# A change to a kernel

A Trainium2 kernel in raw Bass. Each change is traced through the code before it is run; then its result is given, and at the end why.

## The inputs

The reference program's inputs, by name, type and shape:

~~~text
x: float32 [64, 32, 512]
itok_Bx16_0_63: int32 [64, 16]
itok_B_207_1644: int32 [64]
itok_B_0_7: int32 [64]
itok_B_0_23: int32 [64]
itok_B_4_50: int32 [64]
L0_cond_Wq: float32 [4096, 512]
L0_cond_Wk: float32 [1024, 512]
L0_cond_Wv: float32 [1024, 512]
L0_cond_Wo: float32 [512, 4096]
L0_cond_q_norm_w: float32 [128]
L0_cond_k_norm_w: float32 [128]
L0_cond_k_cache: float32 [64, 32, 8, 128]
L0_cond_v_cache: float32 [64, 32, 8, 128]
L1_cond_W: float32 [512, 512]
L1_cond_Wr: float32 [8, 512]
L1_cond_A: float32 [8, 16, 512]
L1_cond_B: float32 [8, 512, 16]
L2_cond_W: float32 [512, 512]
L2_cond_b: float32 [512]
L2_cond_lora_As: float32 [32, 512, 16]
L2_cond_lora_Bs: float32 [32, 16, 512]
L3_cond_A: float32 [64, 512, 16]
L3_cond_B: float32 [64, 16, 512]
~~~

## The kernel

This version passes the check below. Parts that the changes do not touch are left out, as marked.

~~~python
from contextlib import ExitStack
import numpy as np
import concourse.bass as bass
from concourse import mybir
from concourse.alu_op_type import AluOpType as ALU
ACT = mybir.ActivationFunctionType
AX = mybir.AxisListType
F32 = mybir.dt.float32
F32R = mybir.dt.float32r
I32 = mybir.dt.int32
U32 = mybir.dt.uint32
P = 128
B, S, D = 64, 32, 512
DC = D // P
TOK = B * S
TB = P // S
NT = TOK // P
HQ, HK, HD = 32, 8, 128
REP = HQ // HK
NPP, PSIZE, PAGES = 16, 32, 64
L = NPP * PSIZE
KEYS = L + S
KC = L // P
ROWS = REP * S
QUARTER = 4
SLICE = 512
NQ, NK, NV = HQ * HD // SLICE, HK * HD // SLICE, HK * HD // SLICE
NSL = NQ + NK + NV
HS = SLICE // HD
SLOTS = NPP + 2
O_BYTES = 2 * HK * ROWS * 4
WO_EARLY = 24
HI_EARLY = 20
SPLIT_FROM = 6
HALF = HD // 2
# ... lines 36 to 43 left out
ER = E * R1
LOWS = TB * R2
CH = 8
# ... lines 47 to 51 left out
def at_least(engine, sem, value):
    if not (isinstance(value, int) and value <= 0):
        engine.wait_ge(sem, value)
# ... lines 55 to 58 left out
def decoder(nc, x_t, x_rows, w_qkv, wo_t, q_norm_w, k_norm_w, inv_freq, k_pages, v_rows, block_table, seqlens,
            lang, slot2, slot3, w1_t, wr_a_t, b1_rows, w2_t, bias2, a2_rows, b2_rows, b3_rows, a3_rows, out):
    with ExitStack() as whole:
        def sem(name):
            return whole.enter_context(nc.semaphore(name))
        ident = whole.enter_context(nc.sbuf_tensor("ident", [P, P], F32))
        wo_start = nc.sbuf_base
        wo_early = whole.enter_context(nc.sbuf_tensor("wo_early", [P, WO_EARLY, D], F32))
# ... lines 67 to 71 left out
        q_dram = nc.dram_tensor("q_spill", (B, HD, HQ * S), F32, kind="Internal").ap()
        k_dram = nc.dram_tensor("k_spill", (B, HD, HK * S), F32, kind="Internal").ap()
        v_dram = nc.dram_tensor("v_spill", (TOK, HK * HD), F32, kind="Internal").ap()
        o_dram = nc.dram_tensor("o_spill", (B, HD, HQ * S), F32, kind="Internal").ap()
        with nc.Block() as block, ExitStack() as ctx:
            def sb(name, shape, dt=F32):
                return ctx.enter_context(nc.sbuf_tensor(name, shape, dt))
# ... lines 79 to 94 left out
            def load_keys(sp, b, par):
                sp.dma_start(k_t[:, par, NPP].rearrange("p g n -> p (g n)"),
                             k_dram[bass.ds(b, 1)].rearrange("b d n -> (b d) n")).then_inc(qk_in[par], 16)
# ... lines 98 to 100 left out
                for i in range(NPP):
                    sp.dma_start(k_t[:, par, i].rearrange("p g n -> p (g n)"),
                                 k_pages[bass.ds(page[i], 1)].rearrange("b d n -> (b d) n")).then_inc(qk_in[par], 16)
            def load_queries(sp, b, par):
                sp.dma_start(q_t[:, par].rearrange("p g n -> p (g n)"),
                             q_dram[bass.ds(b, 1)].rearrange("b d n -> (b d) n")).then_inc(qk_in[par], 16)
            def name_values(b, par):
                nc.gpsimd.tensor_add(v_row[:, par], page_row[:, bass.ds(b * KC, KC)],
                                     in_page_i[:, :].broadcast_to([P, KC])).then_inc(v_named, 1)
            def gather_values(pool, par, c):
                pool.indirect_dma_start(
                    out=v_c[:, par, c], out_offset=None, in_=v_rows[:, :],
                    in_offset=bass.IndirectOffsetOnAxis(ap=v_row[:, par, c:c + 1], axis=0)).then_inc(v_in[par], 16)
            raw = nc.alloc_sbuf_tensor_at("raw", [P, 2, TB * CH * S], F32, offset=q_start)
            place = [k_start]
            def after(name, shape, halves=""):
                at, n = place[0], int(np.prod(shape[1:])) * 4
# ... lines 118 to 139 left out
            def load_chunk(sp, t, c):
                src = o_dram[bass.ds(t * TB, TB), :, c * CH * S:(c + 1) * CH * S]
# ... lines 142 to 148 left out
            def split_lower(dve, t, c):
                dve.wait_ge(o_hi_done, t * NCH + c + 1)
                nc.vector.tensor_tensor(o_lo[:, c % 2].rearrange("p h (b s) -> p b h s", s=S),
                                        raw[:, c % 2].rearrange("p (b h s) -> p b h s", b=TB, s=S),
                                        o_hi[:, c % 2].bitcast(F32).rearrange("p h (b s) -> p b h s", s=S),
                                        ALU.subtract).then_inc(o_split, 1)
            def load_x(sp, t):
                sp.dma_start(x1[:, :], x_rows[bass.ds(t * P, P), :]).then_inc(x_rows_in, 16)
# ... lines 157 to 168 left out
            projected, copied = project(nc, block, sem, ident, *tables, q_t, k_t, v_c, v_named, wo_early, wo_start, stored, loads, x_t, w_qkv, q_norm_w, k_norm_w,
                    inv_freq, block_table, seqlens, q_dram, k_dram, v_dram)
            own_summed = attend(nc, block, sem, projected, copied, ident, *tables, q_t, k_t, v_c, qk_in, v_in, v_named, wo_early, wo_in, lo_early, hi_early,
# ... lines 172 to 175 left out
            finish(nc, block, sem, own_summed, ident, wo_early, wo_in, lo_early, hi_early, early_split, o_stored, buffers, q_start, early_bytes,
                   raw_in, x_rows_in, w_small_in, load_chunk, load_x, load_weights, split_upper, split_lower, lang, slot2, slot3, a2_rows, b2_rows, b3_rows, a3_rows, out)
def project(nc, block, sem, ident, seq_f, pages, page_row, in_page_i, key_index, q_t, k_t, v_c, v_named, wo_early, wo_start, stored, loads,
# ... lines 179 to 181 left out
    KIND = ["q" if i < NQ else "k" if i < NQ + NK else "v" for i in ORDER]
    TILES = NSL * NT
    GROUPS = NT // QUARTER
    QKS = (NQ + NK) * NT
    assert KIND[0] == KIND[-1] == "v" and "v" not in KIND[1:-1]
    with ExitStack() as ctx:
        def sb(name, shape, dt=F32):
            return ctx.enter_context(nc.sbuf_tensor(name, shape, dt))
# ... lines 190 to 224 left out
        normed = sb("normed", [P, 2, HS, HD])
# ... lines 226 to 231 left out
        flip = [ctx.enter_context(nc.psum_tensor(f"flip{i}", [P, SLICE], F32)) for i in range(2)]
# ... lines 233 to 259 left out
        mm_done = sem("mm_done")
# ... lines 261 to 291 left out
        def _(sp):
# ... lines 293 to 307 left out
            def first_batch(par):
                if par == 0:
                    for i in range(2):
                        sp.wait_ge(stored[i], 16 * (NSL - 1) * GROUPS // 2)
# ... lines 312 to 314 left out
                    split_wait(sp, NSL - 1)
# ... lines 316 to 321 left out
            def store(s, g):
                buf, i = stage[:, g % 2], ORDER[s]
                last = (s * GROUPS + g + 1) * QUARTER
                if KIND[s] == "v":
                    sp.wait_ge(staged_v, v_before(last))
                    at = (i - NQ - NK) * SLICE
# ... lines 328 to 330 left out
                else:
                    sp.wait_ge(staged_qk, qk_before(last))
                    to, at = (q_dram, i * HS * S) if KIND[s] == "q" else (k_dram, (i - NQ) * HS * S)
                    dst = to[g * QUARTER * TB:(g + 1) * QUARTER * TB, :, at:at + HS * S]
                    sp.dma_start(dst.rearrange("b d n -> d b n"),
                                 buf.rearrange("p (b n) -> p b n", n=HS * S)).then_inc(stored[g % 2], 16)
            for s in range(NSL):
                follow_weights(s)
                for g in range(GROUPS):
                    store(s, g)
                    if s == NSL - 1 and g < 2:
                        first_batch(g)
        @block.gpsimd
        def _(pool):
            nc.gpsimd.memset(ident[:, :], 0.0).then_inc(ident_done, 1)
            pool.wait_ge(ident_done, 1)
            nc.gpsimd.affine_select(out=ident[:, :], in_=ident[:, :], compare_op=ALU.not_equal, fill=1.0,
# ... lines 348 to 353 left out
            nc.gpsimd.iota(key_i[:, :], [[1, L]], base=0, channel_multiplier=0).then_inc(iota_done, 1)
# ... lines 355 to 359 left out
            def split(s, c):
                par = s % 2
                if c == 0:
                    w_landed(pool, s)
                    at_least(pool, mm_done, NT * (s - 1))
# ... lines 365 to 368 left out
            def table(to, trig, w, done):
                nc.gpsimd.tensor_mul(to, trig[:, :, :], w.unsqueeze(1).broadcast_to([P, NT, HALF])).then_inc(done, 1)
            def key_table(k):
# ... lines 372 to 375 left out
                to, trig, w = ((straight["k"][:, :, 0:HALF], cos, norm_k[:, 0:HALF]),
                               (cos, cos, norm_k[:, HALF:HD]),
                               (crossed["k"][:, :, 0:HALF], sin, minus_norm[:, 1]),
                               (sin, sin, norm_k[:, 0:HALF]))[k]
                table(to, trig, w, tables_k)
# ... lines 381 to 386 left out
            table(crossed["q"][:, :, HALF:HD], sin, norm_q[:, 0:HALF], crossed_q_done)
# ... lines 388 to 390 left out
            def cross(n):
# ... lines 392 to 395 left out
                at_least(pool, roped_done, m - 1)
                cr = crossed[kind(n)]
                for lo, hi in ((0, HALF), (HALF, 0)):
                    last = nc.gpsimd.tensor_mul(
                        part_c[:, i, :, lo:lo + HALF], normed[:, i, :, hi:hi + HALF],
                        cr[:, t, lo:lo + HALF].unsqueeze(1).broadcast_to([P, HS, HALF]))
                last.then_inc(crossed_done, 1)
            for n in range(NT, TILES + 2):
# ... lines 404 to 406 left out
                if t in (3, 6, 9, 12) and s < NSL:
                    split(s, t // 3 - 1)
            pool.wait_ge(roped_done, QKS)
            for i in range(2):
                pool.wait_ge(stored[i], 16 * (NSL - 1) * GROUPS // 2)
# ... lines 412 to 414 left out
            for par in range(2):
                for c in range(KC):
                    gather_values(pool, par, c)
        @block.scalar
        def _(act):
            def upper(k):
# ... lines 421 to 425 left out
                nc.scalar.activation(x_hi[:, :, cols], x_raw[:, q % 2, :, raw], ACT.Copy).then_inc(x_hi_done, 1)
# ... lines 427 to 429 left out
            def wait_stage(n):
                if n % QUARTER == 0:
                    g = group_of(n)
                    at_least(act, stored[g % 2], 16 * (g // 2))
# ... lines 434 to 436 left out
            def stage_turned(n):
                act.wait_ge(flipped, qk_before(n) + 1)
                wait_stage(n)
                nc.scalar.activation(stage_of(n).rearrange("p (b h s) -> p b h s", h=HS, s=S),
                                     flip[n % 2][:, :].rearrange("p (h b s) -> p b h s", h=HS, s=S), ACT.Copy)\
                    .then_inc(staged_qk, 1)
            def stage_values(n):
                act.wait_ge(mm_done, n + 1)
                wait_stage(n)
                nc.scalar.activation(stage_of(n), acc_of(n)[:, :], ACT.Copy).then_inc(staged_v, 1)
            def drain(n):
                m, i = qk_before(n), n % 2
                act.wait_ge(summed, m + 1)
                nc.scalar.activation(rms[:, i], sumsq[:, i], ACT.Sqrt, bias=eps[:, 0:1], scale=1.0 / HD)\
                    .then_inc(rooted, 1)
                act.wait_ge(rstd_done, m + 1)
                at_least(act, roped_done, m - 1)
                for h in range(HS):
                    last = nc.scalar.activation(normed[:, i, h], acc_of(n)[:, h * HD:(h + 1) * HD], ACT.Copy,
                                                scale=rstd[:, i, h:h + 1])
                last.then_inc(drained, 1)
            def square(n):
                act.wait_ge(mm_done, n + 1)
                nc.scalar.activation(squares[:, n % 2], acc_of(n)[:, :].rearrange("p (h d) -> p h d", d=HD),
                                     ACT.Square).then_inc(squared, 1)
            upper(0)
            for c in range(DC):
                act.wait_ge(w_first[c], 16)
                nc.scalar.activation(w_hi[:, 0, c], w_raw[:, 0, c], ACT.Copy).then_inc(w_hi_done, 1)
# ... lines 466 to 481 left out
        def _(dve):
# ... lines 483 to 487 left out
            def lower(k):
                cols, q, raw = piece(k)
                dve.wait_ge(x_hi_done, k + 1)
                nc.vector.tensor_tensor(x_lo[:, :, cols], x_raw[:, q % 2, :, raw], x_hi[:, :, cols].bitcast(F32),
                                        ALU.subtract).then_inc(x_split, 1)
            nc.vector.memset(eps[:, :], RMS_EPS)
            lower(0)
            for c in (0, 2):
                dve.wait_ge(w_hi_done, c + 1)
                nc.vector.tensor_tensor(w_lo[:, 0, c], w_raw[:, 0, c], w_hi[:, 0, c].bitcast(F32), ALU.subtract)\
# ... lines 498 to 504 left out
            for i in range(TB):
                q = slice(PSIZE * i, PSIZE * (i + 1))
                last = nc.vector.tensor_scalar(pos[q, :], seq_f[q, i::TB], in_page[q, 0:1], None, ALU.add)
            link(last)
            link(nc.vector.tensor_tensor(angle, pos.unsqueeze(2).broadcast_to([P, NT, HALF]),
                                         freq.unsqueeze(1).broadcast_to([P, NT, HALF]), ALU.mult))
            link(nc.vector.tensor_scalar(turns, angle, 1.0 / TWO_PI, ROUND, ALU.mult, ALU.add))
            lower(4)
            link(nc.vector.tensor_scalar(turns, turns, ROUND, None, ALU.subtract))
            link(nc.vector.scalar_tensor_tensor(out=reduced, in0=turns, scalar=-TWO_PI_HI, in1=angle,
                                                op0=ALU.mult, op1=ALU.add))
            link(nc.vector.scalar_tensor_tensor(out=reduced, in0=turns, scalar=-TWO_PI_LO, in1=reduced,
                                                op0=ALU.mult, op1=ALU.add))
# ... lines 518 to 520 left out
            link(nc.vector.tensor_scalar(turns, reduced, TWO_PI / 4, -TWO_PI, ALU.is_gt, ALU.mult))
# ... lines 522 to 525 left out
            for i, norm in enumerate((norm_q, norm_k)):
                nc.vector.tensor_scalar(minus_norm[:, i], norm[:, HALF:HD], -1.0, None, ALU.mult).then_inc(minus_done, 1)
            for i in range(TB):
                q = slice(PSIZE * i, PSIZE * (i + 1))
                nc.vector.tensor_scalar(page_row[q, :].rearrange("p (b c) -> p b c", c=KC),
                                        pages[q, :].rearrange("p (b c i) -> p b c i", c=KC, i=TB)[:, :, :, i],
                                        float(PSIZE), None, ALU.mult)
# ... lines 533 to 535 left out
            for half in (slice(0, HALF), slice(HALF, HD)):
                nc.vector.tensor_tensor(straight["q"][:, :, half], cos, norm_q[:, half].unsqueeze(1).broadcast_to([P, NT, HALF]),
                                        ALU.mult).then_inc(straight_q_done, 1)
            dve.wait_ge(straight_q_done, 2)
            def go_straight(n):
# ... lines 541 to 543 left out
                at_least(dve, roped_done, m)
                dve.wait_ge(drained, m + 1)
                nc.vector.tensor_tensor(part_s[:, :, :], normed[:, i],
                                        straight[kind(n)][:, t].unsqueeze(1).broadcast_to([P, HS, HD]),
                                        ALU.mult).then_inc(straight_done, 1)
# ... lines 549 to 552 left out
            def add(n):
# ... lines 554 to 556 left out
                at_least(dve, flipped, m - 1)
# ... lines 558 to 572 left out
        def _(pe):
            pe.wait_ge(ident_done, 2)
            def first_tile():
                toks, bank = slice(0, P), acc_of(0)[:, :]
                pe.wait_ge(x_hi_done, 1)
                for c in range(DC):
                    pe.wait_ge(w_hi_done, c + 1)
                    pe.matmul(bank, x_hi[:, c, toks], w_hi[:, 0, c], start=c == 0, stop=False)
                pe.wait_ge(x_split, 1)
                for c in range(DC):
                    pe.matmul(bank, x_lo[:, c, toks], w_hi[:, 0, c], start=False, stop=False)
                pe.wait_ge(first_split, DC)
                for c in range(DC):
                    last = pe.matmul(bank, x_hi[:, c, toks], w_lo[:, 0, c], start=False, stop=c == DC - 1)
                last.then_inc(mm_done, 1)
            def multiply(n):
# ... lines 589 to 597 left out
                bank, toks = acc_of(n)[:, :], slice(t * P, (t + 1) * P)
                for c in range(DC):
                    pe.matmul(bank, x_hi[:, c, toks], w_hi[:, s % 2, c], start=c == 0, stop=False)
                    pe.matmul(bank, x_hi[:, c, toks], w_lo[:, s % 2, c], start=False, stop=False)
                    last = pe.matmul(bank, x_lo[:, c, toks], w_hi[:, s % 2, c], start=False, stop=c == DC - 1)
                last.then_inc(mm_done, 1)
            def turn(n):
                m, i = qk_before(n), n % 2
                pe.wait_ge(roped_done, m + 1)
                at_least(pe, staged_qk, m - 1)
                for h in range(HS):
                    last = pe.transpose(flip[i][:, h * P:(h + 1) * P], roped[:, i, h], ident[:, :])
                last.then_inc(flipped, 1)
            first_tile()
            for n in range(1, TILES):
                multiply(n)
                if is_qk(n - 3):
                    turn(n - 3)
        return mm_done, staged_v
def attend(nc, block, sem, projected, copied, ident, seq_f, pages, page_row, in_page_i, key_index, q_t, k_t, v_c, qk_in, v_in, v_named, wo_early,
           wo_in, lo_early, hi_early, hi_early_done, early_split, stored, o_stored, loads, load_chunk, load_first, load_late, split_upper,
           split_lower, wo_t, v_dram, o_dram):
    UNITS = 2 * HK
    PAIRS = B // 2
    BANK = 512
    CUT = 9
    LOW = 2
    QUAD = P // S
# ... lines 626 to 644 stand in the diff
        pt_a = [ps(f"pt_a{i}", [P, BANK]) for i in range(2)]
# ... lines 646 to 657 stand in the diff
        masked_in = sem("mask_built")
        masked = sem("masked")
        weighed = sem("weighed")
        inverted = sem("inverted")
        normed = sem("weights_normed")
        turned = sem("weights_turned")
        pt_a_out = sem("pt_a_out")
        pt_b_out = sem("pt_b_out")
        summed = sem("values_summed")
        own_summed = sem("own_values_summed")
        o_out = sem("o_out")
        QK_DMAS = 2 + NPP
        WO_WITH = [range(0, 0), range(0, 2 * HS, HS), range(2 * HS, 4 * HS, HS), range(4 * HS, WO_EARLY, HS)]
        def over_pairs(engine, emit, tail):
            for p in range(PAIRS):
                emit(p, p == 0)
            tail(PAIRS)
# ... lines 675 to 685 stand in the diff
                             o_t[:, par].rearrange("p g n -> p (g n)")).then_inc(o_stored[par], 16)
            def emit(p):
# ... lines 688 to 710 stand in the diff
            for par in range(2):
                sp.wait_ge(o_stored[par], 16 * TB // 2)
            for c in range(2):
                load_chunk(sp, 0, c)
            store(B - 2, 0)
            load_first(sp)
            sp.wait_ge(summed, (B - 1) * HK)
            store(B - 1, 1)
# ... lines 719 to 726 stand in the diff
                pool.wait_ge(hi_early_done, h + 1)
                nc.gpsimd.tensor_sub(lo_early[:, h], wo_early[:, h], hi_early[:, h].bitcast(F32)).then_inc(early_split, 1)
            def emit(p):
                for par in range(2):
                    b = p * 2 + par
                    pool.wait_ge(summed, (b - 1) * HK)
                    name_values(b, par)
                    pool.wait_ge(v_named, b + 1)
                    for c in range(KC):
                        at_least(pool, summed, (b - 1) * HK + c)
                        gather_values(pool, par, c)
                    if SPLIT_FROM <= b < SPLIT_FROM + HI_EARLY:
                        split_weights(b - SPLIT_FROM)
            for p in range(1, PAIRS):
                emit(p)
        @block.scalar
        def _(act):
# ... lines 744 to 757 stand in the diff
                                     o_banks[quad % 2][:, :], ACT.Copy).then_inc(o_out, 1)
# ... lines 759 to 764 stand in the diff
                        o_evacuate(n // QUAD - 2)
                    act.wait_ge(masked, n + 1)
                    nc.scalar.activation(probs[:, j % SLOTS_P], probs[:, j % SLOTS_P], ACT.Exp, scale=-1.0,
                                         bias=neg_max[:, j % 2:j % 2 + 1],
                                         accum_out=row_sum[:, j % 2:j % 2 + 1]).then_inc(weighed, 1)
            def tail(p):
                n = p * UNITS
                pt_evacuate(n - 3, (n - 3) % 2)
                o_evacuate(n // QUAD - 2)
# ... lines 774 to 777 left out
                o_evacuate(n // QUAD - 1)
            over_pairs(act, emit, tail)
        @block.vector
        def _(dve):
            def pt_evacuate(n, i):
                dve.wait_ge(turned, n + 1)
                at_least(dve, summed, n - 1)
                nc.vector.tensor_copy(p_t[:, i, 0:LOW].rearrange("p c n -> p (c n)"), pt_a[i][:, 0:LOW * ROWS])\
                    .then_inc(pt_a_out, 1)
# ... lines 787 to 798 stand in the diff
                    nc.vector.memset(mask[:, :, L:KEYS], 0.0).then_inc(own_unmasked, 1)
                    dve.wait_ge(own_unmasked, 1)
                for j in range(UNITS):
                    n = p * UNITS + j
                    par, g, i = j // HK, j % HK, j % 2
                    if g == 0:
                        b = p * 2 + par
                        nc.vector.tensor_scalar(mask[:, par, 0:L], key_index[:, :], seq_f[:, bass.ds(b, 1)], NEG,
                                                ALU.is_ge, ALU.mult).then_inc(masked_in, 1)
                        dve.wait_ge(masked_in, b + 1)
                    at_least(dve, turned, n - SLOTS_P + 1)
                    dve.wait_ge(scored, n + 1)
                    nc.vector.tensor_tensor_reduce(out=probs[:, j % SLOTS_P], in0=s_run, in1=mask[:, par], scale=-SCALE,
                                                   scalar=3.0e38, op0=ALU.add, op1=ALU.min,
                                                   accum_out=neg_max[:, i:i + 1]).then_inc(masked, 1)
                    if n >= LAG:
                        pt_evacuate(n - LAG, (n - LAG) % 2)
# ... lines 816 to 828 stand in the diff
                    split_lower(dve, 0, c)
            over_pairs(dve, emit, tail)
        @block.tensor
        def _(pe):
            def score(n, p, j):
                par, g = j // HK, j % HK
                if g == 0:
                    pe.wait_ge(qk_in[par], 16 * QK_DMAS * (p + 1))
                at_least(pe, masked, n)
                if n == 0:
                    pe.wait_ge(copied, NV * NT - 2)
                for columns, slots in ((slice(BANK - CUT * PSIZE, BANK), slice(0, CUT)),
                                       (slice(BANK, BANK - CUT * PSIZE + KEYS), slice(CUT, NPP + 1))):
                    last = pe.matmul(s_bank[:, columns].rearrange("p (s t) -> p s t", t=PSIZE), q_t[:, par, g],
                                     k_t[:, par, slots, g], start=True, stop=True)
                last.then_inc(scored, 1)
            def weigh_values(n):
                par, g, i = n // HK % 2, n % HK, n % 2
                if g == 0:
                    pe.wait_ge(v_in[par], 16 * KC * (n // UNITS + 1))
                if n % QUAD == 0:
                    at_least(pe, o_out, n // QUAD - 1)
                pe.wait_ge(pt_a_out, n + 1)
                for c in range(KC):
                    if c == LOW:
                        pe.wait_ge(pt_b_out, n + 1)
                    last = pe.matmul(o_of(n), v_c[:, par, c, g * HD:(g + 1) * HD], p_t[:, i, c], start=n % QUAD == 0 and c == 0, stop=False)
                last.then_inc(summed, 1)
# ... lines 857 to 904 stand in the diff
           raw_in, x_rows_in, w_small_in, load_chunk, load_x, load_weights, split_upper, split_lower, lang, slot2, slot3, a2_rows, b2_rows, b3_rows, a3_rows, out):
    GATE_STEPS = 10
    assert R2 == R3
    with ExitStack() as ctx:
        def sb(name, shape, dt=F32):
            return ctx.enter_context(nc.sbuf_tensor(name, shape, dt))
        def ps(name, shape):
            return ctx.enter_context(nc.psum_tensor(name, shape, F32))
        raw, wo_late, lo_late, w1, w1_lo, o_hi, o_lo, o_split, wr_a, b1, b1_lo, bias, x1, up2, up2_lo, down2 = buffers
# ... lines 914 to 958 left out
        turn = ps("turn", [P, D])
# ... lines 960 to 963 left out
        own_set, expert_set, lang_set = sem("own_set"), sem("expert_set"), sem("lang_set")
# ... lines 965 to 983 left out
        def of_heads(early, late, h0, h1):
            return early[:, h0:h1] if h1 <= WO_EARLY else late[:, h0 - WO_EARLY:h1 - WO_EARLY]
# ... lines 986 to 996 left out
        def _(sp):
            def follow_chunk(t, c):
                at_least(sp, o_split, t * NCH + c - 1)
                load_chunk(sp, t, c)
            def gather(t, i, wait):
                rows_d, rows_u = (a2_rows, b3_rows)[i], (b2_rows, a3_rows)[i]
                down, up = (down2, down3)[i], ups[i][0]
                _, slot = nc.values_load_multi_w_load_instructions(
                    slots[0:1, bass.ds(t, 1), i].rearrange("o t a -> o (t a)"), engines=[mybir.EngineType.SP],
# ... lines 1006 to 1008 left out
                for a in range(TB):
                    sp.dma_start(down[:, a].rearrange("p c r -> p (c r)"),
                                 rows_d[bass.ds(slot[a], 1)].rearrange("s p n -> (s p) n")).then_inc(down_in[i], 16)
                    for first in (0, LOWS):
                        sp.dma_start(up[first + R2 * a:first + R2 * (a + 1), :],
                                     rows_u[bass.ds(slot[a], 1)].rearrange("s r n -> (s r) n")).then_inc(up_in[i], 16)
            def store(t):
                sp.wait_ge(x4_done, t + 1)
                sp.dma_start(out[bass.ds(t * P, P), :], x[:, :]).then_inc(out_stored, 16)
# ... lines 1018 to 1026 left out
            for par in range(2):
                sp.wait_ge(o_stored[par], 16 * (B // 2))
            for c in range(NCH - 1):
                follow_chunk(1, c)
            def follow(t, ahead):
                follow_chunk(t + 1, NCH - 1)
                if ahead:
# ... lines 1034 to 1036 left out
                if ahead:
                    follow_chunk(t + 2, 1)
                gather(t + 1, 0, True)
                if ahead:
                    follow_chunk(t + 2, 2)
                store(t)
                gather(t + 1, 1, True)
            with sp.Fori(0, NT - 2) as t:
                follow(t, True)
            follow(NT - 2, False)
            store(NT - 1)
# ... lines 1048 to 1054 stand in the diff
            pool.wait_ge(own_set, 2)
            for own, scale in ((own2, LORA_SCALING), (own3, 1.0)):
                for a in range(TB):
                    nc.gpsimd.memset(own[S * a:S * (a + 1), a, :], scale).then_inc(own_set, 1)
            pool.wait_ge(own_set, 2 + 2 * TB)
            for k in POOL_PIECES:
                pool.wait_ge(wo_hi_done, k - FIRST_PIECE + 1)
                low_half, whole_piece, high_half = wo_lower(k)
                nc.gpsimd.tensor_sub(low_half, whole_piece, high_half).then_inc(wo_split_pool, 1)
# ... lines 1064 to 1077 left out
            with pool.Fori(0, NT) as t:
# ... lines 1079 to 1082 left out
        def _(act):
            def upper(t, c):
                at_least(act, chunk_done, t * NCH + c - 1)
                split_upper(act, t, c)
            def x_turn_out(t, layer):
                act.wait_ge(x_turned, t * LAYERS + layer + 1)
                nc.scalar.activation(x_t[:, :, :].rearrange("p c n -> p (c n)"), turn[:, :], ACT.Copy).then_inc(xt_out, 1)
                if layer < 2:
                    nc.scalar.activation(xt_hi[:, :, :].rearrange("p c n -> p (c n)"), turn[:, :], ACT.Copy).then_inc(xt_hi_done, 1)
            def low_turn_out(t, layer):
                n = 2 * low_width(layer)
                act.wait_ge(low_turned, t * LAYERS + layer + 1)
                nc.scalar.activation(low_t[:, :, :].rearrange("p i n -> p (i n)")[:, 0:n], turn[:, 0:n], ACT.Copy)\
                    .then_inc(low_out, 1)
            def upper_up(t, i):
                up, up_hi, _ = ups[i]
                act.wait_ge(up_in[i], (t + 1) * 16 * 2 * TB)
                nc.scalar.activation(up_hi[:, :], up[:, :], ACT.Copy).then_inc(up_hi_done[i], 1)
            def chain(t, ahead, beyond):
# ... lines 1102 to 1107 left out
                if ahead:
                    upper(t + 1, 2)
                x_turn_out(t, 1)
                if ahead:
# ... lines 1112 to 1120 left out
            for k in PIECES:
# ... lines 1122 to 1124 left out
                nc.scalar.activation(hi_late[:, h0:h0 + WO_PIECE], wo_raw(k), ACT.Copy).then_inc(wo_hi_done, 1)
# ... lines 1126 to 1128 left out
            for par in range(2):
                act.wait_ge(o_stored[par], 16 * (B // 2))
            nc.scalar.activation(w1_hi[:, :, :], w1[:, :, :], ACT.Copy).then_inc(w_hi_done, 1)
            nc.scalar.activation(b1_hi[:, :], b1[:, :], ACT.Copy).then_inc(w_hi_done, 1)
            nc.scalar.activation(w2_hi[:, :, :], w2[:, :, :], ACT.Copy).then_inc(w_hi_done, 1)
            upper(1, 0)
            upper(1, 1)
            with act.Fori(0, NT - 2) as t:
# ... lines 1137 to 1140 left out
        def _(dve):
            def lower(t, c):
                split_lower(dve, t, c)
            def lower_x(t, layer):
                dve.wait_ge(xt_hi_done, t * 2 + layer + 1)
                nc.vector.tensor_tensor(xt_lo[:, :, :], x_t[:, :, :], xt_hi[:, :, :].bitcast(F32), ALU.subtract)\
                    .then_inc(xt_lo_done, 1)
            def halve_low(t, layer):
# ... lines 1149 to 1152 left out
                nc.vector.tensor_tensor(low_halves[:, n:2 * n], low[:, 0:n], low_halves[:, 0:n].bitcast(F32), ALU.subtract)\
# ... lines 1154 to 1157 left out
            def chain(t, par, before, ahead, beyond):
# ... lines 1159 to 1170 left out
                if ahead:
                    lower(t + 1, 1)
                link(nc.vector.tensor_scalar(lang_bias[:, :], expert[:, :], lang_f[:, bass.ds(t, 1)], LANG_BIAS,
                                             ALU.is_equal, ALU.mult))
# ... lines 1175 to 1178 left out
                nc.vector.tensor_tensor(gap[:, :], top[:, 1:2], highest[:, :], ALU.subtract).then_inc(gap_done, 1)
# ... lines 1180 to 1183 left out
                link(nc.vector.tensor_scalar(denom[:, :], ratio[:, :], 1.0, 1.0 / MOE_SCALING, ALU.add, ALU.mult))
                link(nc.vector.reciprocal(gate[:, 0:1], denom[:, :]))
                link(nc.vector.tensor_tensor(gate[:, 1:2], gate[:, 0:1], ratio[:, :], ALU.mult))
                link(nc.vector.tensor_scalar(gates1[:, :], expert[:, :], top_f[:, 0:1], gate[:, 0:1], ALU.is_equal, ALU.mult))
                link(nc.vector.tensor_scalar(gates[:, :], expert[:, :], top_f[:, 1:2], gate[:, 1:2], ALU.is_equal, ALU.mult))
# ... lines 1189 to 1191 left out
                nc.vector.tensor_tensor(low[:, :].rearrange("p (e r) -> p e r", r=R1),
                                        slim[:, E:E + ER].rearrange("p (e r) -> p e r", r=R1),
                                        gates[:, :].unsqueeze(2).broadcast_to([P, E, R1]), ALU.mult).then_inc(low_step, 1)
                halve_low(t, 0)
                if ahead:
                    lower(t + 1, 2)
                dve.wait_ge(wide_done, t * LAYERS + 1)
                at_least(dve, out_stored, t * 16)
# ... lines 1200 to 1202 left out
                nc.vector.tensor_tensor(low[:, 0:LOWS], slim[:, 0:LOWS], own2[:, :, :].rearrange("p a r -> p (a r)"),
                                        ALU.mult).then_inc(low_step, 1)
                halve_low(t, 1)
                if ahead:
# ... lines 1207 to 1213 left out
                nc.vector.tensor_tensor(low[:, 0:LOWS], slim[:, 0:LOWS], own3[:, :, :].rearrange("p a r -> p (a r)"),
                                        ALU.mult).then_inc(low_step, 1)
                halve_low(t, 2)
            for k in PIECES:
                if k in DVE_PIECES:
                    dve.wait_ge(wo_hi_done, k - FIRST_PIECE + 1)
                    low_half, whole_piece, high_half = wo_lower(k)
                    nc.vector.tensor_tensor(low_half, whole_piece, high_half, ALU.subtract).then_inc(wo_split, 1)
# ... lines 1222 to 1229 left out
            for par in range(2):
                dve.wait_ge(o_stored[par], 16 * (B // 2))
            chain(0, 0, False, True, True)
            with dve.Fori(0, (NT - 4) // 2) as p:
# ... lines 1234 to 1239 left out
        HEAD_START = 4
        @block.tensor
        def _(pe):
            def heads(t, par, h0, h1):
                for h in range(h0, h1):
# ... lines 1245 to 1261 left out
                    last = pe.matmul(projs[par][:, :], o_lo[:, c % 2, i], upper, start=False, stop=h == HQ - 1)
                    if i == CH - 1:
                        last.then_inc(chunk_done, 1)
            def chain(t, par, ahead, beyond):
                at = [HEAD_START]
                def fill(n):
                    for h in range(at[0], at[0] + n):
                        if h < HQ and ahead:
# ... lines 1270 to 1272 left out
                    at[0] += n
                for layer, (residual, done) in enumerate(((x1, x1_done), (x, x2_done), (x, x3_done))):
                    pe.wait_ge(done, t + 1)
                    for c in range(DC):
                        last = pe.transpose(turn[:, c * P:(c + 1) * P], residual[:, c * P:(c + 1) * P], ident[:, :])
                    last.then_inc(x_turned, 1)
# ... lines 1279 to 1282 left out
                    for c in range(DC):
                        if layer == 0:
                            last = pe.matmul(slim[:, 0:E + ER], x_t[:, c], wr_a[:, c], start=c == 0, stop=c == DC - 1)
                        else:
                            last = pe.matmul(slim[:, 0:LOWS], x_t[:, c], (down2, down3)[layer - 1][:, :, c, :],
                                             start=c == 0, stop=c == DC - 1)
                    last.then_inc(slim_done, 1)
                    if layer < 2:
                        w_hi, w_lo = ((w1_hi, w1_lo), (w2_hi, w2_lo))[layer]
                        if layer == 0:
                            at_least(pe, x4_done, t)
# ... lines 1294 to 1305 left out
                    for i in range(2 * low_width(layer) // P):
                        last = pe.transpose(turn[:, i * P:(i + 1) * P], low_halves[:, i * P:(i + 1) * P].bitcast(F32), ident[:, :])
                    last.then_inc(low_turned, 1)
                    fill((3, 3, 4)[layer])
                    pe.wait_ge(low_out, t * LAYERS + layer + 1)
                    if layer == 0:
# ... lines 1312 to 1315 left out
                        last = pe.matmul(wide[:, :], low_t[:, 1], b1_hi[:, :], start=False, stop=True)
                    else:
# ... lines 1318 to 1320 left out
                        last = pe.matmul(wide[:, :], low_t[:, 0], up_lo[:, :], start=False, stop=True)
                    last.then_inc(wide_done, 1)
                    fill((2, 2, 0)[layer])
                assert at[0] == HQ + HEAD_START
# ... lines 1325 to 1328 left out
            with pe.Fori(0, (NT - 4) // 2) as p:
# ... lines 1330 to 1334 left out
def kernel(**inputs):
# ... lines 1336 to 1343 left out
    exponent = np.arange(0, HD, 2, dtype=np.float32) / np.float32(HD)
    arrays = {
        "x_t": chunked(x).reshape(P, DC, 4, TOK // 4).transpose(2, 0, 1, 3),
        "x_rows": x,
        "w_qkv": chunked(w).reshape(P, DC, NSL, SLICE).transpose(2, 0, 1, 3),
# ... lines 1349 to 1377 left out
~~~

## The check

Each version is built for the chip and then run in the instruction-level simulator with its race detector on. The run must end, and the outputs must be finite and agree with the reference within bounds. A version can fail by a data race, a semaphore race, a deadlock, NaN or inf, wrong values, a read of memory that it has not written, or a refusal by the build. The simulator fills memory that was never written with NaN and refuses most reads of bytes that still belong to an earlier tile.

## Change 1, to the kernel above

~~~diff
--- before.py
+++ after.py
@@ -626,19 +626,22 @@
     QUADS = HK // QUAD
     SLOTS_P = QUAD
     LAG = 3
+    FIRST_VALUES, VALUES_AT = 2, 5
     with ExitStack() as ctx:
         def sb(name, shape, dt=F32):
             return ctx.enter_context(nc.sbuf_tensor(name, shape, dt))
         def ps(name, shape):
             return ctx.enter_context(nc.psum_tensor(name, shape, F32))
-        v_own = sb("v_own", [P, 2, HK * HD])
+        v_raw = sb("v_raw", [S, 2, HK * HD])
+        v_own = sb("v_own", [P, 2, HK * HD], F32R)
         mask = sb("mask", [P, 2, KEYS])
         probs = sb("probs", [P, SLOTS_P, KEYS])
-        own = sb("own", [P, 2, QUAD, S])
+        own = sb("own", [P, SLOTS_P, QUAD, S], F32R)
         neg_max = sb("neg_max", [P, 2])
         row_sum = sb("row_sum", [P, 2])
         inv_sum = sb("inv_sum", [P, 2])
-        p_t = sb("p_t", [P, 2, KC + 1, ROWS])
+        p_t = sb("p_t", [P, 2, KC, ROWS])
+        own_t = sb("own_t", [P, 2, ROWS], F32R)
         o_t = nc.alloc_sbuf_tensor_at("o_t", [P, 2, HK, ROWS], F32, offset=o_start(nc))
         s_bank = ps("s_bank", [P, 2 * BANK])
         s_run = s_bank[:, BANK - CUT * PSIZE:BANK - CUT * PSIZE + KEYS]
@@ -646,12 +649,14 @@
         pt_b = [ps(f"pt_b{i}", [P, BANK]) for i in range(2)]
         o_banks = [ps(f"o_bank{i}", [P, BANK]) for i in range(2)]
         def own_of(n):
-            return own[:, n // QUAD % 2].rearrange("p u s -> p (u s)")
+            return own[:, n % SLOTS_P].rearrange("p k s -> p (k s)").bitcast(F32)
         def is_last(n):
             return n % QUAD == QUAD - 1
         assert nc.sbuf_base <= hi_start(nc)
         load_keys, load_queries, name_values, gather_values = loads
-        v_own_in = [sem("v_own_in0"), sem("v_own_in1")]
+        v_raw_in = [sem("v_raw_in0"), sem("v_raw_in1")]
+        v_hi_done, v_lo_done = sem("v_hi_done"), sem("v_lo_done")
+        own_hi_done, own_out = sem("own_hi_done"), sem("own_weights_out")
         own_cleared = sem("own_cleared")
         own_unmasked = sem("own_unmasked")
         scored = sem("scored")
@@ -675,11 +680,7 @@
         @block.sync
         def _(sp):
             def load_v_own(b, par):
-                at_least(sp, own_summed, (b - 1) * QUADS)
-                for a in range(QUAD):
-                    to = v_own[a * S:(a + 1) * S, par].rearrange("p (q a d) -> p q a d", a=QUAD, d=HD)[:, :, a]
-                    src = v_dram[bass.ds(b * S, S), :].rearrange("s (q a d) -> s q a d", a=QUAD, d=HD)[:, :, a]
-                    sp.dma_start(to, src).then_inc(v_own_in[par], 16)
+                sp.dma_start(v_raw[:, par], v_dram[bass.ds(b * S, S), :]).then_inc(v_raw_in[par], 16)
             def store(b, par):
                 sp.wait_ge(o_out, b * QUADS + QUADS)
                 sp.dma_start(o_dram[bass.ds(b, 1)].rearrange("b d n -> (b d) n"),
@@ -688,23 +689,29 @@
                 for par in range(2):
                     b = p * 2 + par
                     early = isinstance(b, int)
+                    first = early and b < len(WO_WITH)
                     if not (early and b < 2):
                         sp.wait_ge(scored, (b - 1) * HK)
                         load_keys(sp, b, par)
                         load_queries(sp, b, par)
-                    load_v_own(b, par)
-                    if early:
+                    if early and b == 0:
+                        load_v_own(b, par)
+                    if not (early and b == B - 1):
+                        at_least(sp, v_lo_done, b)
+                        load_v_own(b + 1, 1 - par)
+                    if first:
                         for h in WO_WITH[b]:
                             sp.dma_start(wo_early[:, h:h + HS], wo_t[:, h:h + HS, :]).then_inc(wo_in, 16)
                     if not (early and b < 2):
                         store(b - 2, par)
             for i in range(2):
                 sp.wait_ge(stored[i], 16 * NSL * (NT // QUARTER) // 2)
-            sp.wait_ge(own_cleared, 2)
+            sp.wait_ge(projected, NSL * NT)
             emit(0)
             emit(1)
-            with sp.Fori(2, PAIRS) as p:
+            with sp.Fori(2, PAIRS - 1) as p:
                 emit(p)
+            emit(PAIRS - 1)
             sp.wait_ge(scored, (B - 1) * HK)
             load_late(sp)
             sp.wait_ge(scored, B * HK)
@@ -719,8 +726,8 @@
         @block.gpsimd
         def _(pool):
             pool.wait_ge(projected, NSL * NT)
-            for par in range(2):
-                nc.gpsimd.memset(v_own[:, par], 0.0).then_inc(own_cleared, 1)
+            nc.gpsimd.memset(v_own[3 * S:4 * S, :, :].bitcast(F32), 0.0).then_inc(own_cleared, 1)
+            nc.gpsimd.memset(own[:, :, 3].bitcast(F32), 0.0).then_inc(own_cleared, 1)
             def split_weights(h):
                 pool.wait_ge(wo_in, 16 * (WO_EARLY // HS))
                 nc.gpsimd.tensor_copy(hi_early[:, h], wo_early[:, h]).then_inc(hi_early_done, 1)
@@ -744,14 +751,21 @@
             def pt_evacuate(n, i):
                 act.wait_ge(turned, n + 1)
                 at_least(act, summed, n - 1)
-                upto = KC + 1 if is_last(n) else KC
-                if is_last(n):
-                    at_least(act, own_summed, n // QUAD)
-                nc.scalar.activation(p_t[:, i, LOW:upto].rearrange("p c n -> p (c n)"), pt_b[i][:, 0:(upto - LOW) * ROWS],
+                nc.scalar.activation(p_t[:, i, LOW:KC].rearrange("p c n -> p (c n)"), pt_b[i][:, 0:(KC - LOW) * ROWS],
                                      ACT.Copy).then_inc(pt_b_out, 1)
+                at_least(act, own_summed, n - 1)
+                nc.scalar.activation(own_t[:, i], pt_b[i][:, (KC - LOW) * ROWS:(KC - LOW + 1) * ROWS], ACT.Copy)\
+                    .then_inc(own_out, 1)
+            def upper_values(b):
+                act.wait_ge(v_raw_in[b % 2], 16 * (b // 2 + 1))
+                at_least(act, own_summed, (b - 1) * HK)
+                if b < 2:
+                    act.wait_ge(projected, NSL * NT)
+                for k in range(2):
+                    nc.scalar.activation(v_own[k * S:(k + 1) * S, b % 2], v_raw[:, b % 2], ACT.Copy).then_inc(v_hi_done, 1)
             def o_evacuate(quad):
                 b, q = quad // QUADS, quad % QUADS
-                act.wait_ge(own_summed, quad + 1)
+                act.wait_ge(own_summed, (quad + 1) * QUAD)
                 if q == 0:
                     at_least(act, o_stored[b % 2], b // 2 * 16)
                 nc.scalar.activation(o_t[:, b % 2, q * QUAD:(q + 1) * QUAD].rearrange("p g n -> p (g n)"),
@@ -759,6 +773,10 @@
             def emit(p, first):
                 for j in range(UNITS):
                     n = p * UNITS + j
+                    if n == FIRST_VALUES:
+                        upper_values(0)
+                    if n % HK == VALUES_AT and n // HK + 1 < B:
+                        upper_values(n // HK + 1)
                     if n >= LAG:
                         pt_evacuate(n - LAG, (n - LAG) % 2)
                     if n >= 2 * QUAD and n % QUAD == 0:
@@ -787,12 +805,19 @@
             def invert(n, i):
                 dve.wait_ge(weighed, n + 1)
                 nc.vector.reciprocal(inv_sum[:, i:i + 1], row_sum[:, i:i + 1]).then_inc(inverted, 1)
-            def normalise(j):
+            def normalise(n, j):
                 inverse = inv_sum[:, j % 2:j % 2 + 1]
-                nc.vector.tensor_scalar(own[:, j // QUAD % 2, j % QUAD], probs[:, j % SLOTS_P, L:KEYS], inverse, None, ALU.mult)\
+                i, of_own = j % SLOTS_P, probs[:, j % SLOTS_P, L:KEYS]
+                nc.vector.tensor_scalar(own[:, i, 0:3:2], of_own.unsqueeze(1).broadcast_to([P, 2, S]), inverse, None, ALU.mult)\
+                    .then_inc(own_hi_done, 1)
+                nc.vector.tensor_scalar(probs[:, i, 0:L], probs[:, i, 0:L], inverse, None, ALU.mult).then_inc(normed, 1)
+                dve.wait_ge(own_hi_done, n + 1)
+                nc.vector.scalar_tensor_tensor(own[:, i, 1], of_own, inverse, own[:, i, 0].bitcast(F32), ALU.mult, ALU.subtract)\
                     .then_inc(normed, 1)
-                nc.vector.tensor_scalar(probs[:, j % SLOTS_P, 0:L], probs[:, j % SLOTS_P, 0:L], inverse, None, ALU.mult)\
-                    .then_inc(normed, 1)
+            def lower_values(b):
+                dve.wait_ge(v_hi_done, 2 * b + 2)
+                nc.vector.tensor_tensor(v_own[2 * S:3 * S, b % 2], v_raw[:, b % 2], v_own[0:S, b % 2].bitcast(F32), ALU.subtract)\
+                    .then_inc(v_lo_done, 1)
             def emit(p, first):
                 if first:
                     dve.wait_ge(projected, NSL * NT)
@@ -816,13 +841,17 @@
                     if n >= 1:
                         invert(n - 1, 1 - i)
                         dve.wait_ge(inverted, n)
-                        normalise((j - 1) % UNITS)
+                        normalise(n - 1, (j - 1) % UNITS)
+                    if n == FIRST_VALUES:
+                        lower_values(0)
+                    if n % HK == VALUES_AT + 1 and n // HK + 1 < B:
+                        lower_values(n // HK + 1)
             def tail(p):
                 n = p * UNITS
                 pt_evacuate(n - 3, (n - 3) % 2)
                 invert(n - 1, 1)
                 dve.wait_ge(inverted, n)
-                normalise(UNITS - 1)
+                normalise(n - 1, UNITS - 1)
                 for m in (n - 2, n - 1):
                     pt_evacuate(m, m % 2)
                 for c in range(2):
@@ -857,48 +886,44 @@
             def o_of(n):
                 at = n % QUAD * ROWS
                 return o_banks[n // QUAD % 2][:, at:at + ROWS]
-            def weigh_own(quad):
-                par = quad // QUADS % 2
-                if quad % QUADS == 0:
-                    pe.wait_ge(v_own_in[par], 16 * QUAD * (quad // (2 * QUADS) + 1))
-                for n in range(quad * QUAD, quad * QUAD + QUAD):
-                    g = n % HK
-                    last = pe.matmul(o_of(n), v_own[:, par, g * HD:(g + 1) * HD], p_t[:, 1, KC], start=False, stop=is_last(n))
-                last.then_inc(own_summed, 1)
+            def weigh_own(n):
+                b, g = n // HK, n % HK
+                if g == 0:
+                    pe.wait_ge(v_hi_done, 2 * b + 2)
+                    pe.wait_ge(v_lo_done, b + 1)
+                pe.wait_ge(own_out, n + 1)
+                pe.matmul(o_of(n), v_own[:, b % 2, g * HD:(g + 1) * HD], own_t[:, n % 2], start=False, stop=is_last(n))\
+                    .then_inc(own_summed, 1)
             def turn(n):
                 i = n % 2
                 at_least(pe, pt_a_out, n - 1)
                 at_least(pe, pt_b_out, n - 1)
+                at_least(pe, own_out, n - 1)
                 if n == 0:
                     pe.wait_ge(copied, NV * NT)
+                    pe.wait_ge(own_cleared, 2)
                 pe.wait_ge(normed, 2 * n + 2)
                 for c in range(KC):
                     bank, at = (pt_a, c) if c < LOW else (pt_b, c - LOW)
-                    last = pe.transpose(bank[i][:, at * ROWS:(at + 1) * ROWS],
-                                        probs[:, n % SLOTS_P, c * P:(c + 1) * P], ident[:, :])
-                if is_last(n):
-                    at = KC - LOW
-                    last = pe.transpose(pt_b[i][:, at * ROWS:(at + 1) * ROWS], own_of(n), ident[:, :])
-                last.then_inc(turned, 1)
+                    pe.transpose(bank[i][:, at * ROWS:(at + 1) * ROWS], probs[:, n % SLOTS_P, c * P:(c + 1) * P], ident[:, :])
+                at = KC - LOW
+                pe.transpose(pt_b[i][:, at * ROWS:(at + 1) * ROWS], own_of(n), ident[:, :]).then_inc(turned, 1)
             def emit(p, first):
                 for j in range(UNITS):
                     n = p * UNITS + j
                     score(n, p, j)
                     if n >= LAG + 1:
                         weigh_values(n - LAG - 1)
-                        if is_last(n - LAG - 1):
-                            weigh_own((n - LAG - 1) // QUAD)
+                        weigh_own(n - LAG - 1)
                     if n >= 2:
                         turn(n - 2)
             def tail(p):
                 n = p * UNITS
-                weigh_values(n - 4)
-                turn(n - 2)
-                weigh_values(n - 3)
-                turn(n - 1)
-                weigh_values(n - 2)
-                weigh_values(n - 1)
-                weigh_own(n // QUAD - 1)
+                for m, ahead in ((n - 4, n - 2), (n - 3, n - 1), (n - 2, None), (n - 1, None)):
+                    weigh_values(m)
+                    weigh_own(m)
+                    if ahead is not None:
+                        turn(ahead)
             over_pairs(pe, emit, tail)
         return own_summed
 def finish(nc, block, sem, own_summed, ident, wo_early, wo_in, lo_early, hi_early, early_split, o_stored, buffers, early_start, early_bytes,
@@ -1048,7 +1073,7 @@
             sp.wait_ge(out_stored, 16 * NT)
         @block.gpsimd
         def _(pool):
-            pool.wait_ge(own_summed, 2 * B)
+            pool.wait_ge(own_summed, HK * B)
             nc.gpsimd.iota(expert_i[:, :], [[1, E]], base=0, channel_multiplier=0).then_inc(expert_set, 1)
             for own in (own2, own3):
                 nc.gpsimd.memset(own[:, :, :], 0.0).then_inc(own_set, 1)
~~~

### Trace

1. Hunks in order.
- Constants `FIRST_VALUES, VALUES_AT = 2, 5`. New `v_raw` [32,2,1024], `own_t`; `v_own` and `own` become F32R; `own` is [P,4,4,32]; `p_t` loses chunk KC.
- `own_of` indexes `n % SLOTS_P`; new semaphores `v_raw_in`, `v_hi_done`, `v_lo_done`, `own_hi_done`, `own_out`.
- `load_v_own` is one DMA into `v_raw`, without its `own_summed` wait.
- SP `emit` prefetches batch b+1 behind `v_lo_done`; the `own_cleared` wait becomes `projected`; the last pair leaves the `Fori`.
- Pool memsets cover `v_own[96:128]` and `own[:, :, 3]`.
- ACT: `pt_evacuate` also writes `own_t`; new `upper_values`; `o_evacuate` waits `(quad + 1) * QUAD`.
- ACT `emit` calls `upper_values`.
- DVE: `normalise` has three instructions; new `lower_values`, called in `emit`; tail signature.
- PE: `weigh_own` per unit; `turn` transposes `own_of(n)` every unit; tail interleaved.
- `finish`: Pool waits `own_summed >= HK * B`.

2. Counts. QUAD = 4, QUADS = 2, UNITS = 16, 512 units. `own_summed` rises once per unit, ending at 512 = `HK * B`. `o_evacuate(0)` needs 4, `o_evacuate(127)` needs 512. `normed` still rises twice per unit, matching `2 * n + 2`. `v_hi_done` ends at 128, `v_lo_done` at 64: b = 0 at n = 2, then b+1 at n = 8b+5 (ACT) and 8b+6 (DVE), for b+1 up to 63. `v_raw_in[b % 2]` needs 16 for b = 0 and 1, 32 for b = 2, 512 for b = 63. All are reachable. In `Fori(2, 31)`, `early` is false, so the prefetch runs for b = 4..61; `emit(31)` has `first` false and skips the prefetch at b = 63.

3. Can a load overwrite `v_raw` under a reader? Load b+1 goes to slot `1 - par`, last read for batch b-1. The wait is `at_least(sp, v_lo_done, b)`: b increments mean `lower_values(b-1)` completed, and it waited `v_hi_done >= 2b`, so both ACT copies completed too. At b = 1, load 2 into slot 0 waits for count 1, `lower_values(0)`. The same wait separates DMAs on one semaphore: ACT passed `v_raw_in` for batch b-1 before the next DMA on that parity issues. The first loads follow `projected` and `stored`, which cover `v_dram`.

4. Can `v_own` be rewritten under the PE? `upper_values(b)` waits `own_summed >= (b - 1) * HK`, the end of batch b-2, same parity. For b = 2 that is 8, called at n = 13. `lower_values(b)` inherits it through `v_hi_done`. `weigh_own` at g = 0 waits for both semaphores. Rows 96:128 come from the memset, ordered by `pe.wait_ge(own_cleared, 2)` in `turn(0)`, which precedes `weigh_own(0)`. Every byte has a writer before its first read.

5. `own`, slot n % 4. Columns 0 and 2 come from the `tensor_scalar`, column 1 from the `scalar_tensor_tensor` after `own_hi_done >= n + 1`. `turn(n)` waits `normed >= 2n + 2`, the second increment, which stands behind that wait, so all three columns are complete. Reuse: `normalise(n)` runs in trip n+1 after `at_least(dve, turned, n - 2)`, turns 0..n-3, which includes the last reader `turn(n-4)`. In the tail, `normalise(511)` follows `turned >= 510`. The `probs` slot is rewritten only after `turned`, hence after the third instruction's read.

6. `own_t` and `pt_b`. The ACT write waits `own_summed >= n - 1`, which includes `weigh_own(n-2)`, the last reader of slot n % 2. `turn(n)` waits `own_out >= n - 1` before writing `pt_b[i]`, columns 0:384 of a 512 bank. Both reads of `pt_b` are on ACT and DVE reads only `pt_a`, so no two engines read one of these banks.

7. Deadlock? SP at batch b waits `v_lo_done >= b + 0`, produced at n = 8(b-1)-2 for b ≥ 2; keys for b were issued before. ACT needs load b+1 at n = 8b+5; SP issues it after `scored >= 8(b-1)` and `store(b-3)`, which needs `o_evacuate(2b-5)` at n = 8b-12. At b = 1: SP waits for `lower_values(0)` at n = 2, which needs only scores 0..2 and load 0. PE trip n: `weigh_own(n-4)` needs ACT's `pt_evacuate(n-4)` from trip n-1, needing `turn(n-4)` (PE trip n-2) and `weigh_own(n-6)` (trip n-2). `o_evacuate` at n = 8 needs `weigh_own(3)` from PE trip 7. `weigh_own(8)` at trip 12 needs `lower_values(1)` from n = 6. The tail order 508, turn 510, 509, turn 511 satisfies `own_out >= 509` and `510`. No cycle forms.

8. Accumulation. `start` is set only at `n % QUAD == 0 and c == 0`. The Trainium skill, "PSUM — Partial Sum Buffer", states that the first flagged matmul clears the bank's bits and later groups on disjoint columns overwrite where bits are clear. Sequence: values(0), own(0) adds on columns 0:128, values(1) overwrites 128:256, own(1) adds. `stop` falls on unit 3, the last matmul issued in the bank. `o_out >= n // QUAD - 1` guards the bank against ACT.

9. Values. Transposed `own` has partitions (k, s): hi, lo, hi, 0. `v_own` rows are hi, hi, lo, 0. The sum is hi·hi + lo·hi + hi·lo, with only lo·lo dropped. The F32R write of `own_t` rounds values already rounded.

10. Operand legality. `upper_values` with k = 1 reads partitions 0:32 and writes 32:64, single input, quadrant-aligned. `lower_values` has both SBUF inputs starting at partition 0, output at 64. The Trainium skill, "VectorE: DVE Perf Modes", describes the refusal and the hang as arising from inputs that start apart; these start together. The `scalar_tensor_tensor` inputs and scalar all start at 0. The `weigh_own` matmul has both operands F32R with 128 output partitions. The memsets and the transpose use F32 views of F32R tensors; whether the build demands an F32R-typed producer for the zero rows of `v_own`, the Trainium skill does not say.

11. Space. `v_raw` adds 8192 bytes per partition, `own` 1024 more, `own_t` 1024, `p_t` 1024 less: 9216 bytes net. `assert nc.sbuf_base <= hi_start(nc)` decides, and `hi_start` is left out, so the total cannot be formed.

12. Aliasing with the buffers of `project`. `v_raw` is written after `stored` reaches its full count and `projected`; the stores waited on all staging. The memsets follow `projected` plus Pool's earlier `roped_done` wait. ACT writes `v_own` at n = 2, after `masked` waits and `projected`. The former order memset-before-DMA on `v_own` is no longer needed, since the memset rows are disjoint from the ACT and DVE rows.

13. Semaphore ambiguity. `own_hi_done`, `own_out`, `v_hi_done` and `v_lo_done` each have one incrementing engine, and each wait names a count complete for its batch or unit.

14. Weighing. No printed line yields a race, a cycle or a wrong sum. The open risks are at build: the 9216 extra bytes and the F32R handling, both undecided by printed lines. The riskiest new access is the prefetch DMA into `v_raw[:, 1 - par]`, closed by `at_least(sp, v_lo_done, b)`. The forecast is a pass.

Verdict before the run: it passes the check (chance of passing: 66 in 100).

### Result

The version failed with a data race.

~~~text
RaceCondition: Serialization hazard (Pool instruction with Q7 core 0 writing SBUF partitions 96-111 then Pool instruction with Q7 core 6 writing SBUF partitions 96-111): the earlier instruction is Pool instruction #440 and engine Pool is only synchronized with Pool instructions through #431 when the current instruction issues; two Q7 cores both reading, or both writing, the same 16 SBUF partitions at the same time can corrupt data and hang the Pool engine (seen on trn2 hardware). Make the Pool engine wait for the earlier instruction's completion before it issues the current one.
Earlier instruction:
I-9484 :  PL Memset wait:S[mm_done]>=192 out=[dt.float32@v_own_set+196608:[[2048, 32], [1, 2048]]] mode=Const constant=0  update:S[own_cleared]++1
Current instruction:
I-9485 :  PL Memset out=[dt.float32@own_set+96:[[512, 128], [128, 4], [1, 32]]] mode=Const constant=0  update:S[own_cleared]++1
~~~

## Trying a fix

The earlier instruction, Pool #440 (I-9484), clears `v_own[3 * S:4 * S, :, :]`: 32 partitions starting at 3 * 32 = 96. Q7 cores are counted from the operand's start, so core 0 writes 96-111. The current one, I-9485, clears `own[:, :, 3]` over 128 partitions from 0, so core 6 writes 96-111. Pool has synchronised only through #431, and no wait stands between the two. The bytes are disjoint; the shared partitions are the hazard. The change set this off by narrowing the memset of `v_own`, which covered all partitions before, to start at 96. A repair can make Pool wait for the first memset. `own_cleared` already counts it, so a wait for 1 between them suffices and also covers the later `name_values` and `split_weights`. The shifted memsets printed in `finish` are already fenced by `own_set` waits.

~~~diff
--- before.py
+++ after.py
@@ -728,4 +728,5 @@
             pool.wait_ge(projected, NSL * NT)
             nc.gpsimd.memset(v_own[3 * S:4 * S, :, :].bitcast(F32), 0.0).then_inc(own_cleared, 1)
+            pool.wait_ge(own_cleared, 1)
             nc.gpsimd.memset(own[:, :, 3].bitcast(F32), 0.0).then_inc(own_cleared, 1)
             def split_weights(h):
~~~

The second memset can issue only after the first has completed, so cores 0 and 6 no longer overlap on partitions 96-111. The count stays 2, as `turn(0)` needs, and Pool waits only for its own increment, so no cycle arises. The build has already accepted the space and types. What remains is a fault hidden behind this one, likely an overlap of the moved buffers with those of `project`, or a numerical bound. A pass is the likelier outcome. Chance of passing: 80 in 100.

The patched version passed the check.

The run confirms that the missing wait was the fault and that nothing else in the change fails the check; the patched version was not run on a chip. The wait is a real cure: the second memset issues only after the first has completed. It gives up only the overlap of those two memsets and undoes nothing of the change. No other printed place needs mending.

## Why change 1 failed

The Trainium skill, "GPSIMD Engine Reference", states that consecutive Pool instructions are no barrier between the Q7 cores; that two cores must not both read, or both write, the same 16 partitions at once is the message's own rule. Before the change the two memsets of `v_own[:, par]` also had no wait between them, but both began at partition 0, so each partition kept its core. The message reports corruption and hangs seen on trn2; the chip case is not run.

The trace in hindsight. Steps 4, 10 and 12 touched the memsets, but none set one against the other. Step 12 says "The memsets follow `projected` plus Pool's earlier `roped_done` wait", then compares them only with ACT and DVE writes. It never asked whether two consecutive Pool instructions on different tensors need an order. A weak clue was printed: the `ident` memset is followed by `pool.wait_ge(ident_done, 1)` before `affine_select`, while the new pair has no wait. That wait orders two accesses to the same bytes, so it shows only that Pool instructions may need a wait between them.

Correction: step 14's "No printed line yields a race" is false. Its space and F32R risks did not arise: the patched version keeps both and passes.

To carry over. When a change adds a Pool compute instruction or moves the start partition of one, look for another whose operand starts at a different partition and overlaps its partition range, both reading or both writing. Check that Pool waits for the earlier one's completion before it issues the later one, even if they use different tensors or other instructions stand between them.
